# A change to a kernel

A Trainium2 kernel in raw Bass. Each change is traced through the code before it is run; then its result is given, and at the end why.

## The inputs

From the reference program:

~~~python
kernel_name = 'mk_decoder_preln_d1_seqx_r8_05e152'
~~~

The reference program's inputs, by name, type and shape:

~~~text
x: float32 [32, 128, 128]
ctx_1024: float32 [32, 128, 128]
L0_attn_w_qkv: float32 [384, 128]
L0_attn_w_out: float32 [128, 128]
L0_xattn_Wq: float32 [128, 128]
L0_xattn_bq: float32 [128]
L0_xattn_Wk: float32 [128, 128]
L0_xattn_bk: float32 [128]
L0_xattn_Wv: float32 [128, 128]
L0_xattn_bv: float32 [128]
L0_xattn_Wo: float32 [128, 128]
L0_xattn_bo: float32 [128]
L0_ffn_gate_w: float32 [128, 8]
L0_ffn_w1: float32 [8, 128, 512]
L0_ffn_w2: float32 [8, 512, 128]
~~~

## The kernel

This version passes the check below. Parts that the changes do not touch are left out, as marked.

~~~python
import math
from itertools import zip_longest
import numpy as np
import concourse.bass as bass
from concourse import mybir
P = 128
B = 32
HEADS, HD = 16, 8
BLK = 32
NBLK = P // BLK
G = 4
NG = HEADS // G
WIN = 2 * BLK
CHUNKS = 2 * NG
VD = HD + 1
VROW = G * VD
HALF = NG // 2
SELF_WINDOW, CROSS_WINDOW = 32, 16
SCALE = 1.0 / math.sqrt(HD)
EPS = 1e-5
MASKED = -1e30
E, F, TOPK = 8, 512, 2
FC = F // P
TOKENS = B * P
CAP = TOKENS + P
ROW = P + 4
BLOCKS = (TOKENS * TOPK + E * (P - 1)) // P
U = 8
C_IDENT = 0
C_COS = C_IDENT + P
C_SIN = C_COS + P
C_MASKS = C_SIN + P
C_HEAD = C_MASKS + 4 * WIN
C_BEFORE = C_HEAD + G
C_IOTA = C_BEFORE + P
C_ROWNO = C_IOTA + E
C_REGION = C_ROWNO + 1
C_END = C_REGION + E
BLOCK_ORDER = (0, 2, 1, 3)
def shape_constants():
    c = np.zeros((P, C_END), np.float32)
    c[:, C_IDENT:C_IDENT + P] = np.eye(P)
    inv = (1.0 / np.float32(10000.0) ** (np.arange(0, HD, 2, dtype=np.float32) / np.float32(HD))).astype(np.float32)
    ang = (np.arange(P, dtype=np.float32)[:, None] * inv[None, :]).astype(np.float32)
    cos, sin = np.cos(ang).astype(np.float32), np.sin(ang).astype(np.float32)
    feat = np.arange(P) % HD
    cosT = cos.T[feat % (HD // 2)]
    sinT = sin.T[feat % (HD // 2)] * np.where(feat < HD // 2, -1.0, 1.0)[:, None]
    c[:, C_COS:C_COS + P], c[:, C_SIN:C_SIN + P] = cosT, sinT
    for first in range(2):
        for q in range(BLK):
            for k in range(WIN):
                key, at = k - BLK, q
                if first and key < 0:
                    own, cross = False, k < min(at + 1, CROSS_WINDOW - 1 - at)
                else:
                    own = key <= at and at - key < SELF_WINDOW
                    cross = key <= at and at - key < CROSS_WINDOW and (not first or key - (at - CROSS_WINDOW + 1) <= at)
                for n, allowed in enumerate((own, cross)):
                    c[q::BLK, C_MASKS + (2 * n + first) * WIN + k] = 0.0 if allowed else MASKED
    for p in range(P):
        c[p, C_HEAD + (p // HD) % G] = 1.0
        c[p, C_BEFORE + p + 1:C_BEFORE + P] = 1.0
        c[p, C_IOTA:C_IOTA + E] = np.arange(E)
        c[p, C_ROWNO] = p
        c[p, C_REGION:C_REGION + E] = np.arange(E) * CAP
    return c
def build(nc, x_in, ctxT_in, consts_in, wself_in, wcross_in, cols_in, rows_in, gate_in, w1_in, w2_in, out):
    from contextlib import ExitStack
    F32, BF16, I32, U32 = mybir.dt.float32, mybir.dt.bfloat16, mybir.dt.int32, mybir.dt.uint32
    ALU, ACT, AX = mybir.AluOpType, mybir.ActivationFunctionType, mybir.AxisListType
    ctx = ExitStack()
    with ctx:
        def sb(name, shape, dt=F32):
            return ctx.enter_context(nc.sbuf_tensor(name, shape, dt))
        def pb(name):
            return ctx.enter_context(nc.psum_tensor(name, [P, 512], F32))
        def sem(name):
            return ctx.enter_context(nc.semaphore(name))
        sent = nc.dram_tensor("sent_rows", [(E + 1) * CAP, ROW], F32, kind="Internal").ap()
        results = nc.dram_tensor("expert_results", [TOPK * TOKENS, P], F32, kind="Internal").ap()
        x = sb("x", [P, B * P])
        consts = sb("consts", [P, C_END])
        wself = sb("wself", [P, 6 * P])
        wcross = sb("wcross", [P, 4 * P])
        cols = sb("cols", [P, 2])
        rows = sb("rows", [P, 2 * P])
        gate = sb("gate", [P, E])
        w1 = sb("w1", [P, E * F])
        w2 = sb("w2", [P, E * F])
# ... lines 91 to 95 left out
        stats = sb("stats", [P, 2, 6])
        mean_var = sb("mean_var", [P, 2, 2])
# ... lines 98 to 100 left out
        rstd = sb("rstd", [P, 2])
        xn = sb("xn", [P, 2, P])
        xnT = sb("xnT", [P, 2, P])
        ctxT = sb("ctxT", [P, 2, P])
        turned_cos = sb("turned_cos", [P, 2, P])
        turned_sin = sb("turned_sin", [P, 2, P])
        qk = sb("qk", [P, 2, P])
        k_heads = sb("k_heads", [P, G, BLK + P])
        shift = sb("shift", [P, HEADS], BF16)
        probs = sb("probs", [P, 2, 2, HEADS // 2, BLK])
# ... lines 111 to 117 left out
        p_scores = ctx.enter_context(nc.psum_tensor("p_scores", [P, HEADS, P], F32))
        p_probsT, p_qk, p_v_bank, p_att_bank = pb("p_probsT"), pb("p_qk"), pb("p_v_bank"), pb("p_att_bank")
        p_v, p_xT, p_x3T, p_bvo = [p_v_bank[:, i * P:(i + 1) * P] for i in range(4)]
# ... lines 121 to 161 left out
        CH = 4
# ... lines 163 to 165 left out
        s_moe_w = sem("expert_weights_loaded")
        s_const = sem("constants_made")
        s_zero = sem("buffers_cleared")
        s_ctx = [sem(f"ctx_loaded{i}") for i in range(2)]
        s_stats, s_mv, s_ve, s_rstd = sem("stats_made"), sem("mean_var_made"), sem("var_eps_made"), sem("rstd_made")
        s_xn, s_xTraw, s_xT = sem("xn_made"), sem("xT_in_psum"), sem("xT_made")
        s_bo = sem("bo_added")
        s_qkraw, s_rot, s_qk = sem("qk_in_psum"), sem("rotary_parts"), sem("qk_made")
        s_spread = sem("qk_spread")
        s_scores, s_max, s_shifted = sem("scores_made"), sem("max_made"), sem("scores_shifted")
        s_rows_w, s_bvo, s_bvo_sb, s_bias = sem("bias_rows_loaded"), sem("bv_out_in_psum"), sem("bv_out_made"), sem("out_bias_made")
        s_probs, s_pTraw, s_pT = sem("probs_made"), sem("probsT_in_psum"), sem("probsT_made")
# ... lines 178 to 194 left out
        block = ctx.enter_context(nc.Block())
        def cv(at, n):
            return consts[:, at:at + n]
        def x_of(n):
            return x[:, bass.ts(n, P)]
        ident = cv(C_IDENT, P)
        def natural(tile):
            return tile.rearrange("p (lo hi k) -> p hi lo k", lo=2, k=BLK)
        def group_cols(tile, g):
            return tile.rearrange("p (r g d) -> p r g d", g=G, d=HD)[:, :, g, :]
        FIRST = -5
        TURN = 4
        LOOP_FROM = (2, 8)
        LAST = (B, B + 5)
        def emit(*steps_at_once):
            for _ in zip_longest(*steps_at_once):
                pass
        def attend(eng, self_step, cross_step):
            def looped(step, first, loop_from, end):
                turns = (B - 5 - loop_from) // TURN
                for c in range(first, loop_from):
                    emit(step(0, c))
                with eng.Fori(0, turns) as h:
                    for c in range(loop_from, loop_from + TURN):
                        emit(step(h, c))
                for c in range(loop_from + TURN * turns, end):
                    emit(step(0, c))
            looped(self_step, FIRST, LOOP_FROM[0], B + FIRST)
            eng.wait_ge(s_w, 16 * 4)
            for c in range(B + FIRST, LAST[0] + 1):
                emit(self_step(0, c), cross_step(0, c - B))
            looped(cross_step, LAST[0] + 1 - B, LOOP_FROM[1], LAST[1] + 1)
        def runs(h, c, lead):
            return not isinstance(h, int) or 0 <= c + lead < B
        def wait(eng, s, value):
            if not isinstance(value, int) or value > 0:
                eng.wait_ge(s, value)
        def plain(eng):
            eng.sem_inc(s_plain, 1)
        POOL_CHUNKS = (2, 5)
        DVE_CHUNKS = tuple(t for t in range(B // CH) if t not in POOL_CHUNKS)
        def add_results(eng, compute, chunks, s_added):
            for m, t in enumerate(chunks):
                part = x[:, t * CH * P:(t + 1) * CH * P].rearrange("p (b d) -> p b d", d=P)
                eng.wait_ge(s_read[t], 16)
                for k in range(TOPK):
                    if k:
                        eng.wait_ge(s_added, TOPK * m + k)
                    compute.tensor_tensor(part, part, back[:, t, :, k, :], ALU.add).then_inc(s_added, 1)
        def send_pads(eng, experts):
            eng.wait_ge(s_pads, 3)
            for e in experts:
                first = eng.value_load(region_end[0:1, e:e + 1], min_val=e * CAP, max_val=(e + 1) * CAP - P)
                eng.dma_start(sent[bass.ds(first, P), :], pad_row[:, :]).then_inc(s_padsent, 16)
        @block.sync
        def _(sp):
            xv = x_in.rearrange("b s d -> s b d")
            xs = x[:, :].rearrange("p (b d) -> p b d", d=P)
            sp.dma_start(xs[:, 0:4, :], xv[:, 0:4, :]).then_inc(s_x[0], 16)
            sp.dma_start(wself[:, :], wself_in).then_inc(s_wself, 16)
            for b in (4, 11, 18, 25):
                sp.dma_start(xs[:, b:b + 7, :], xv[:, b:b + 7, :]).then_inc(s_x[1], 16)
            sp.dma_start(w1[:, :], w1_in).then_inc(s_moe_w, 16)
            sp.dma_start(w2[:, :], w2_in).then_inc(s_moe_w, 16)
            for slot in range(2):
                sp.dma_start(ctxT[:, slot, :], ctxT_in[slot]).then_inc(s_ctx[slot], 16)
            sp.wait_ge(s_pads, 2)
            sp.dma_start(sent[E * CAP:E * CAP + P, :], pad_row[:, :]).then_inc(s_padsent, 16)
            with sp.Fori(1, B // 2) as h:
              for slot in range(2):
                  sp.wait_ge(s_vraw, 2 * h + (B + slot - 1))
                  sp.dma_start(ctxT[:, slot, :], ctxT_in[bass.ds(2 * h + slot, 1)].rearrange("o p t -> (o p) t")).then_inc(s_ctx[slot], 16)
            send_pads(sp, range(E // 2))
            for slot in range(U):
                sp.wait_ge(s_back[slot], 16 * len(range(slot, BLOCKS, U)))
            rv = results.rearrange("(s t n) d -> s t (n d)", s=P, t=B // CH)
            ov = out.rearrange("b s d -> s b d")
            for t in range(B // CH):
                sp.dma_start(back[:, t, :, :, :].rearrange("p b k d -> p (b k d)"), rv[:, t, :]).then_inc(s_read[t], 16)
            for t in range(B // CH):
                if t in POOL_CHUNKS:
                    sp.wait_ge(s_sum_pool, TOPK * (POOL_CHUNKS.index(t) + 1))
                else:
                    sp.wait_ge(s_sum, TOPK * (DVE_CHUNKS.index(t) + 1))
                sp.dma_start(ov[:, t * CH:(t + 1) * CH, :], xs[:, t * CH:(t + 1) * CH, :]).then_inc(s_out, 16)
            sp.wait_ge(s_out, 16 * (B // CH))
        def attention(kind):
            base = B * kind
            own = kind == 0
            w = wself if own else wcross
            wq, wqr, wk, wkr, wv, wo = (
                [w[:, i * P:(i + 1) * P] for i in range(6)] if own
                else [w[:, 0:P], None, w[:, P:2 * P], None, w[:, 2 * P:3 * P], w[:, 3 * P:4 * P]])
            def exists(h, c, lead):
                return not isinstance(h, int) or 0 <= base + c + lead < 2 * B
            def folds_bias(h, c):
                return not own and isinstance(h, int) and c == FIRST
            def pe_step(h, c):
                def at(lead):
                    return TURN * h + (c + lead)
                def count(lead):
                    return TURN * h + (c + lead + base)
                def v_bank_read():
                    if isinstance(h, int) and base + c == B + FIRST + 1:
                        nc.tensor.wait_ge(s_bvo_sb, 1)
                    if exists(h, c, 1):
                        wait(nc.tensor, s_v, count(1) + 1)
                    if exists(h, c, 2) and isinstance(h, int):
                        wait(nc.tensor, s_xT, count(2) + 1)
                if runs(h, c, 1):
                    n = count(1)
                    wait(nc.tensor, s_probs, 2 * n)
                    nc.tensor.wait_ge(s_spread, n + 1)
                    plain(nc.tensor)
# ... lines 309 to 320 left out
                                                      start=False, stop=False, skip_group_check=True)
                        mm.then_inc(s_scores, 1)
                yield
                if runs(h, c, 2):
                    n = count(2)
                    nc.tensor.wait_ge(s_xT, n + 1)
                    if not runs(h, c, 1):
                        wait(nc.tensor, s_qk, n)
                    tokens = xnT[:, (c + 2) % 2, :]
                    if own:
                        nc.tensor.matmul(p_qk[:, 0:P], wq, tokens, start=True, stop=True)
                        nc.tensor.matmul(p_qk[:, P:2 * P], wk, tokens, start=True, stop=True)
                        nc.tensor.matmul(p_qk[:, 2 * P:3 * P], wqr, tokens, start=True, stop=True)
                        nc.tensor.matmul(p_qk[:, 3 * P:4 * P], wkr, tokens, start=True, stop=True).then_inc(s_qkraw, 1)
                    else:
                        slot = (c + 2) % 2
                        nc.tensor.matmul(p_qk[:, 0:P], wq, tokens, start=True, stop=True)
                        nc.tensor.wait_ge(s_ctx[slot], 8 * TURN * h + 16 * ((c + 2) // 2 + 1))
                        nc.tensor.matmul(p_qk[:, P:2 * P], wk, natural(ctxT[:, slot, :]), start=True, stop=True).then_inc(s_qkraw, 1)
                yield
                if runs(h, c, -1):
                    n = count(-1)
                    nc.tensor.wait_ge(s_att, n + 1)
                    nc.tensor.transpose(p_attT, att[:, :], ident).then_inc(s_aTraw, 1)
                yield
                if runs(h, c, 0):
# ... lines 347 to 383 left out
                if not own and runs(h, c, -2):
                    n = at(-2)
                    if not runs(h, c, 2):
                        v_bank_read()
                    nc.tensor.wait_ge(s_xn3, n + 1)
                    nc.tensor.transpose(p_x3T, xn3[:, (c - 2) % 4, :], ident).then_inc(s_x3Traw, 1)
                if runs(h, c, 3):
                    n = count(3)
                    if not runs(h, c, 2):
                        v_bank_read()
                    nc.tensor.wait_ge(s_xn, n + 1)
                    nc.tensor.transpose(p_xT, xn[:, (c + 3) % 2, :], ident).then_inc(s_xTraw, 1)
                if folds_bias(h, c):
                    v_bank_read()
                    nc.tensor.matmul(p_bvo, bvcol[:, 0:1].to_broadcast([P, P]), wo, start=True, stop=True).then_inc(s_bvo, 1)
                yield
                if runs(h, c, 0):
# ... lines 401 to 417 left out
            def turn_probs(half):
                for i in range(CHUNKS // 2):
                    ks, r = i // 2, i % 2
                    mm = nc.tensor.transpose(p_probsT[:, i * P:(i + 1) * P],
                                             probs[:, half, ks, r * G:(r + 1) * G, :].rearrange("p g k -> p (g k)"), ident)
                return mm
            def act_step(h, c):
                def at(lead):
                    return TURN * h + (c + lead)
                def count(lead):
                    return TURN * h + (c + lead + base)
                def v_bank_written():
                    if isinstance(h, int) and base + c == B + FIRST:
                        nc.scalar.wait_ge(s_bvo, 1)
                    if exists(h, c, 2):
                        wait(nc.scalar, s_vraw, count(2) + 1)
                    if exists(h, c, 3):
                        wait(nc.scalar, s_xTraw, count(3) + 1)
                    if not own and runs(h, c, -2):
                        nc.scalar.wait_ge(s_x3Traw, at(-2) + 1)
                def copy_probsT(half):
                    n = count(0)
                    nc.scalar.wait_ge(s_pTraw, 2 * n + 1 + half)
                    nc.scalar.copy(probsT[:, 4 * half:4 * half + 4, :],
                                   p_probsT[:, :].rearrange("p (m q) -> p m q", q=P)).then_inc(s_pT, 1)
                def exponent(half):
                    n = count(1)
                    nc.scalar.wait_ge(s_shifted, 2 * n + 1 + half)
                    nc.scalar.activation(probs[:, half, :, :, :].rearrange("p s h k -> p h s k"),
                                         p_scores[:, half * 8:half * 8 + 8, 0:WIN].rearrange("p h (s k) -> p h s k", s=2),
                                         ACT.Exp, scale=SCALE).then_inc(s_probs, 1)
                if not own and runs(h, c, 2):
                    n = count(2)
                    nc.scalar.wait_ge(s_qkraw, n + 1)
                    nc.scalar.activation(qk[:, 1, :], p_qk[:, P:2 * P], ACT.Identity, bias=cols[:, 1:2])
                    nc.scalar.activation(qk[:, 0, :], p_qk[:, 0:P], ACT.Identity, bias=cols[:, 0:1]).then_inc(s_qk, 1)
                yield
                if runs(h, c, -1):
                    n = count(-1)
                    nc.scalar.wait_ge(s_aTraw, n + 1)
                    nc.scalar.copy(attT[:, :], p_attT).then_inc(s_aT, 1)
                yield
                if runs(h, c, 0):
# ... lines 461 to 468 left out
                if runs(h, c, 1):
                    exponent(1)
                yield
                if runs(h, c, 3):
                    n = count(3)
                    v_bank_written()
                    nc.scalar.copy(xnT[:, (c + 3) % 2, :], p_xT).then_inc(s_xT, 1)
                if not own and runs(h, c, -2):
                    if not runs(h, c, 3):
                        v_bank_written()
                    nc.scalar.copy(x3T[:, :], p_x3T).then_inc(s_x3T, 1)
                if runs(h, c, 2):
                    n = count(2)
                    slot = (c + 2) % 4
                    if not runs(h, c, 3):
                        v_bank_written()
                    if n_is_first(n):
                        nc.scalar.wait_ge(s_zero, 6)
# ... lines 487 to 497 left out
            def pool_step(h, c):
                def count(lead):
                    return TURN * h + (c + lead + base)
# ... lines 501 to 504 left out
                if runs(h, c, 2):
# ... lines 506 to 508 left out
                    nc.gpsimd.tensor_tensor(k_heads[:, :, BLK:], qk[:, 1:2, :].to_broadcast([P, G, P]),
                                            cv(C_HEAD, G).unsqueeze(2).to_broadcast([P, G, P]), ALU.mult).then_inc(s_spread, 1)
                if not own and (not isinstance(h, int) or c <= B):
                    route_pool(h, c, [c - 6])
                yield
                if not own and runs(h, c, 4):
                    nc.gpsimd.wait_ge(s_xn, count(4) + 1)
                    nc.gpsimd.tensor_tensor(x_of(TURN * h + (c + 4)), x_of(TURN * h + (c + 4)), rows[:, P:2 * P], ALU.add).then_inc(s_bo, 1)
                yield
                if runs(h, c, 5) or (not own and runs(h, c, -1)):
                    n = count(5)
                    both = 1 if own else 2
                    nc.gpsimd.wait_ge(s_mv, n + 1)
                    if exists(h, c, 4):
                        wait(nc.gpsimd, s_xn, n)
                    if not own and runs(h, c, -2):
                        nc.gpsimd.wait_ge(s_xn3, TURN * h + (c - 1))
                    nc.gpsimd.tensor_tensor(var_eps[:, 0:both], mean_var[:, 0:both, 1:2].squeeze(2),
                                            eps[:, 0:1].to_broadcast([P, both]), ALU.add).then_inc(s_ve, 1)
                    nc.gpsimd.wait_ge(s_ve, n + 1)
                    nc.gpsimd.tensor_tensor(rstd[:, 0:both], var_eps[:, 0:both], minus_half[:, 0:1].to_broadcast([P, both]), ALU.pow).then_inc(s_rstd, 1)
                if not own and isinstance(h, int) and c >= B and c % 2 == 0:
                    route_pool(h, c, [c - 5] if c == B else [c - 6, c - 5])
            def add_result(h, c):
                if runs(h, c, -1):
                    n = TURN * h + (c - 1 + base)
                    nc.vector.wait_ge(s_proj, n + 1)
                    if not own:
                        nc.vector.wait_ge(s_bo, n - base + 1)
                    nc.vector.tensor_tensor(x_of(TURN * h + (c - 1)), x_of(TURN * h + (c - 1)), p_proj, ALU.add).then_inc(s_res, 1)
            def normalise(h, c):
                norm_now, norm3_now = runs(h, c, 4), not own and runs(h, c, -2)
                if norm_now or norm3_now:
                    n = TURN * h + (c + 4 + base)
                    nc.vector.wait_ge(s_rstd, n + 1)
                    if norm_now:
                        if not runs(h, c, 1):
                            wait(nc.vector, s_xTraw, n - 1)
                        nc.vector.tensor_scalar(xn[:, c % 2, :], x_of(TURN * h + (c + 4)), mean_var[:, 0, 0:1], rstd[:, 0:1],
                                                    ALU.subtract, ALU.mult).then_inc(s_xn, 1)
                    if norm3_now:
                        wait(nc.vector, s_rows, TURN * h + (c - 5))
                        nc.vector.tensor_scalar(xn3[:, (c - 2) % 4, :], x_of(TURN * h + (c - 2)), mean_var[:, 1, 0:1], rstd[:, 1:2],
                                                    ALU.subtract, ALU.mult).then_inc(s_xn3, 1)
            def turn_qk(h, c):
                if not runs(h, c, 2):
                    return
                n = TURN * h + (c + 2 + base)
                nc.vector.wait_ge(s_qkraw, n + 1)
                pq = p_qk[:, :].rearrange("p (t f k) -> p t f k", t=2, f=2)
                nc.vector.tensor_tensor(turned_cos[:, :, :], pq[:, 0], cv(C_COS, P).unsqueeze(1).to_broadcast([P, 2, P]), ALU.mult)
                nc.vector.tensor_tensor(turned_sin[:, :, :], pq[:, 1], cv(C_SIN, P).unsqueeze(1).to_broadcast([P, 2, P]), ALU.mult).then_inc(s_rot, 1)
                nc.vector.wait_ge(s_rot, n + 1)
                nc.vector.tensor_tensor(qk[:, :, :], turned_cos[:, :, :], turned_sin[:, :, :], ALU.add).then_inc(s_qk, 1)
            def dve_step(h, c):
                def at(lead):
                    return TURN * h + (c + lead)
                def count(lead):
                    return TURN * h + (c + lead + base)
                if runs(h, c, 1):
                    n = count(1)
                    for half in range(2):
                        nc.vector.wait_ge(s_scores, 2 * n + 1 + half)
                        nc.vector.tensor_reduce(shift[:, half * 8:half * 8 + 8], p_scores[:, half * 8:half * 8 + 8, 0:WIN],
                                                AX.X, ALU.max).then_inc(s_max, 1)
                yield
                if own:
                    turn_qk(h, c)
                add_result(h, c)
                normalise(h, c)
                if not own:
                    route_dve_bank(h, c)
                    route_dve(h, c)
                yield
                if runs(h, c, 5) or (not own and runs(h, c, -1)):
                    n = count(5)
                    if isinstance(h, int):
                        wait(nc.vector, s_rstd, n)
                    if runs(h, c, 5):
                        if own and isinstance(h, int) and c == -1:
                            nc.vector.wait_ge(s_x[1], 64)
                        if isinstance(h, int):
                            plain(nc.vector)
                        nc.vector.bn_stats(stats[:, 0, :], x_of(at(5))).then_inc(s_stats, 1)
                    if not own and runs(h, c, -1):
                        nc.vector.wait_ge(s_res, count(-1) + 1)
                        plain(nc.vector)
                        nc.vector.bn_stats(stats[:, 1, :], x_of(at(-1))).then_inc(s_st3, 1)
                    if runs(h, c, 5):
                        nc.vector.wait_ge(s_stats, n + 1)
                        plain(nc.vector)
                        a = nc.vector.bn_aggr(mean_var[:, 0, :], stats[:, 0, :])
                    if not own and runs(h, c, -1):
                        nc.vector.wait_ge(s_st3, at(-1) + 1)
                        plain(nc.vector)
                        a = nc.vector.bn_aggr(mean_var[:, 1, :], stats[:, 1, :])
                    a.then_inc(s_mv, 1)
                yield
                if runs(h, c, 0):
                    n = count(0)
                    nc.vector.wait_ge(s_attraw, n + 1)
                    heads = p_att.rearrange("p (h v) -> p h v", v=VD)
                    nc.vector.reciprocal(inv_sum[:, :, :], heads[:, :, HD:VD]).then_inc(s_inv, 1)
                    nc.vector.wait_ge(s_inv, n + 1)
                    nc.vector.tensor_tensor(att[:, :].rearrange("p (h d) -> p h d", d=HD), heads[:, :, 0:HD],
                                            inv_sum[:, :, :].to_broadcast([P, HEADS, HD]), ALU.mult).then_inc(s_att, 1)
            return pe_step, act_step, pool_step, dve_step
        def n_is_first(n):
            return isinstance(n, int) and n == 0
        CHOOSE_STEPS, PLACE_STEPS = 6, 8
        def choosing(h, c):
            if c % 2 == 0 and runs(h, c, -4):
                return True, TURN // 2 * h + (c - 4) // 2
            return False, None
        def placing(h, c):
            if c % 2 == 1 and runs(h, c, -5):
                return True, TURN // 2 * h + (c - 5) // 2
            return False, None
# ... lines 627 to 648 left out
        def route_bank(eng, h, c):
            now, pair = choosing(h, c)
            if now:
                eng.wait_ge(s_choose, CHOOSE_STEPS * pair + 1)
            now, pair = placing(h, c)
            if now:
                eng.wait_ge(s_begun, pair + 1)
        def route_act(h, c):
            if runs(h, c, -2):
                n = TURN * h + (c - 2)
                nc.scalar.wait_ge(s_x3Traw, n + 1)
                wait(nc.scalar, s_gate, n)
                nc.scalar.copy(x3T[:, :], p_x3T).then_inc(s_x3T, 1)
        def fill_rows(h, c):
            if runs(h, c, -4):
                n = TURN * h + (c - 4)
                t = c % 4
                if not isinstance(h, int) or c - 4 >= 4:
                    nc.scalar.wait_ge(s_sent[t], 32 * h + 32 * ((c - 4) // 4))
                nc.scalar.wait_ge(s_xn3, n + 1)
                nc.scalar.copy(row[:, t, :, 0:P], xn3[:, t:t + 1, :].to_broadcast([P, TOPK, P])).then_inc(s_rows, 1)
        def ratio_act(h, c):
            now, pair = choosing(h, c)
            if now:
                nc.scalar.wait_ge(s_choose, CHOOSE_STEPS * pair + 3)
                wait(nc.scalar, s_place, PLACE_STEPS * pair - PLACE_STEPS + 4)
                for t in range(2):
                    a = nc.scalar.activation(ratio[:, t, :], top[:, t, 0:1], ACT.Exp, bias=top[:, t, 1:2], scale=-1.0)
                a.then_inc(s_ratio, 1)
        def route_pool(h, c, tiles):
            for tile in tiles:
                if isinstance(h, int) and not 0 <= tile < B:
                    continue
                t = tile % 4
                nc.gpsimd.wait_ge(s_slot, TURN // 2 * h + tile // 2 + 1)
                nc.gpsimd.wait_ge(s_rows, TURN * h + tile + 1)
                plain(nc.gpsimd)
                for k in range(TOPK):
                    nc.gpsimd.indirect_dma_start(out=sent, out_offset=bass.IndirectOffsetOnAxis(ap=slot_u[:, t, k:k + 1], axis=0),
                                                 in_=row[:, t, k, :], in_offset=None).then_inc(s_sent[t], 16)
        def route_dve_bank(h, c):
            V = nc.vector
            now, pair = choosing(h, c)
            if now:
                V.wait_ge(s_gate, 2 * pair + 2)
                V.tensor_copy(logits[:, :, :], p_logits.rearrange("p (t e) -> p t e", t=2)).then_inc(s_choose, 1)
            now, pair = placing(h, c)
            if now:
                V.wait_ge(s_placed, pair + 1)
                wait(V, s_begun, pair)
                V.tensor_tensor(place[:, :, :], begin[:, :].unsqueeze(1).to_broadcast([P, 2 * TOPK, E]),
                                p_place[:, 0:2 * TOPK * E].rearrange("p (g e) -> p g e", e=E), ALU.add).then_inc(s_place, 1)
                V.wait_ge(s_place, PLACE_STEPS * pair + 1)
                V.tensor_tensor(begin[:, :], begin[:, :], p_total, ALU.add).then_inc(s_begun, 1)
        def route_dve(h, c):
            V = nc.vector
            now, pair = choosing(h, c)
            if now:
                def done(op):
                    op.then_inc(s_choose, 1)
                def needs(j):
                    V.wait_ge(s_choose, CHOOSE_STEPS * pair + j)
                needs(1)
                wait(V, s_ratio, pair)
                plain(V)
                done(V.max(top[:, 0, :], logits[:, 0, :]))
                done(V.max(top[:, 1, :], logits[:, 1, :]))
                needs(3)
                plain(V)
                done(V.max_index(top_at[:, 0, :], top[:, 0, :], logits[:, 0, :]))
                done(V.max_index(top_at[:, 1, :], top[:, 1, :], logits[:, 1, :]))
                needs(5)
                done(V.tensor_copy(top_atf[:, :, :], top_at[:, :, 0:TOPK]))
                needs(6)
                wait(V, s_placed, pair)
                V.tensor_tensor(onehot[:, 0:2 * TOPK, :], cv(C_IOTA, E).unsqueeze(1).to_broadcast([P, 2 * TOPK, E]),
                                top_atf[:, :, :].rearrange("p t k -> p (t k)").unsqueeze(2).to_broadcast([P, 2 * TOPK, E]),
                                ALU.is_equal).then_inc(s_onehot, 1)
            now, pair = placing(h, c)
            if now:
                def done(op):
                    op.then_inc(s_place, 1)
                def needs(j):
                    V.wait_ge(s_place, PLACE_STEPS * pair + j)
                V.wait_ge(s_ratio, pair + 1)
                done(V.tensor_scalar(ratio1[:, :, :], ratio[:, :, :], 1.0, None, ALU.add))
                half = slice((c - 5) % 4, (c - 5) % 4 + 2)
                if not isinstance(h, int) or c - 5 >= 4:
                    for t in range(half.start, half.stop):
                        V.wait_ge(s_sent[t], 32 * h + 32 * ((c - 5) // 4))
                needs(2)
                done(V.reciprocal(row[:, half, 0, P:P + 1], ratio1[:, :, :]))
                needs(3)
                done(V.tensor_tensor(row[:, half, 1, P:P + 1], row[:, half, 0, P:P + 1], ratio[:, :, :], ALU.mult))
                needs(1)
                V.wait_ge(s_onehot, pair + 1)
                done(V.tensor_tensor(mine[:, :, :], place[:, :, :], onehot[:, 0:2 * TOPK, :], ALU.mult))
                done(V.tensor_copy(row[:, half, :, P + 1:P + 2].squeeze(3), result_no[:, :, :]))
                needs(5)
                done(V.tensor_reduce(slot_f[:, :], mine[:, :, :], AX.X, ALU.add))
                needs(6)
                done(V.tensor_scalar(result_no[:, :, :], result_no[:, :, :], float(2 * TOPK), None, ALU.add))
                needs(8)
                V.tensor_copy(slot_u[:, half, :].rearrange("p t k -> p (t k)"), slot_f[:, :]).then_inc(s_slot, 1)
        def route_table():
            V = nc.vector
            count = [0]
            def chain(op):
                op.then_inc(s_table, 1)
                count[0] += 1
                V.wait_ge(s_table, count[0])
# ... lines 760 to 782 left out
        def table_pe():
            nc.tensor.wait_ge(s_block, 1)
            for which in range(2):
                mm = nc.tensor.matmul(p_block[0:1, which * P:(which + 1) * P], block_f[:, which:which + 1], ident, start=True, stop=True)
            mm.then_inc(s_blockT, 1)
        LEAD = 6
# ... lines 789 to 801 left out
        def block_there(h, c, lead):
            return not isinstance(h, int) or 0 <= c + lead < BLOCKS
        def table_at(which, i):
            return block_tab[0:1, which, bass.ds(i, 1)]
# ... lines 806 to 829 left out
        def first_row(i):
            return nc.scalar.value_load(table_at(1, i), min_val=0, max_val=E * CAP)
        def read_rows(h, c, lead, first=None):
            slot = (c + lead) % U
            n = U * h + (c + lead)
            if not isinstance(h, int) or c + lead >= U:
                nc.scalar.wait_ge(s_y, n + 1 - U)
            if first is None:
                first = first_row(n)
            nc.scalar.dma_start(got[:, slot, :], sent[bass.ds(first, P), :]).then_inc(s_got[slot], 16)
# ... lines 840 to 864 left out
            def col(lead):
                if c + lead not in cols:
                    cols[c + lead] = nc.vector.value_load(table_at(0, n + lead), min_val=0, max_val=(E - 1) * F)
                return cols[c + lead]
# ... lines 869 to 884 left out
        def expert_pool(h, c, _):
            n = U * h + c
            if block_there(h, c, -1):
                slot = (c - 1) % U
                nc.gpsimd.wait_ge(s_y, n)
                plain(nc.gpsimd)
                nc.gpsimd.indirect_dma_start(out=results, out_offset=bass.IndirectOffsetOnAxis(ap=result_at[:, slot:slot + 1], axis=0),
                                             in_=weighted[:, slot, :], in_offset=None,
                                             bounds_check=TOPK * TOKENS - 1, oob_is_err=False).then_inc(s_back[slot], 16)
        kinds = [attention(0), attention(1)]
        @block.tensor
        def _(pe):
            pe.wait_ge(s_consts, 16)
            pe.wait_ge(s_wself, 16)
            pe.wait_ge(s_const, 8)
            pe.wait_ge(s_zero, 10)
            attend(pe, kinds[0][0], kinds[1][0])
            pe.wait_ge(s_slot, B // 2)
            table_pe()
            expert_steps(pe, expert_pe)
# ... lines 905 to 934 left out
        def _(dve):
# ... lines 936 to 962 left out
            route_table()
            dve.wait_ge(s_moe_w, 32)
            dve.wait_ge(s_tab, 1)
            expert_steps(dve, expert_dve)
            add_results(dve, nc.vector, DVE_CHUNKS, s_sum)
def laid_out(i):
    f = lambda a: np.asarray(a)
    qkv, wo = f(i["L0_attn_w_qkv"]), f(i["L0_attn_w_out"])
    half = np.arange(P).reshape(HEADS, 2, HD // 2)[:, ::-1].reshape(-1)
    q, k, v = qkv[0:P], qkv[P:2 * P], qkv[2 * P:]
    order = np.concatenate([np.arange(b * BLK, (b + 1) * BLK) for b in BLOCK_ORDER])
    c = np.ascontiguousarray
    return {
        "x_in": c(f(i["x"])),
        "ctxT_in": c(f(i["ctx_1024"])[:, order].transpose(0, 2, 1)),
        "consts_in": shape_constants(),
        "wself_in": c(np.concatenate([q.T, q[half].T, k.T, k[half].T, v.T, wo.T], axis=1)),
        "wcross_in": c(np.concatenate([f(i["L0_xattn_W" + s]).T for s in "qkvo"], axis=1)),
        "cols_in": c(np.stack([f(i["L0_xattn_bq"]), f(i["L0_xattn_bk"])], axis=1)),
        "rows_in": c(np.concatenate([f(i["L0_xattn_bv"]), f(i["L0_xattn_bo"])])),
        "gate_in": c(f(i["L0_ffn_gate_w"])),
        "w1_in": c(f(i["L0_ffn_w1"]).transpose(1, 0, 2).reshape(P, E * F)),
        "w2_in": c(f(i["L0_ffn_w2"]).reshape(E, FC, P, P).transpose(2, 0, 1, 3).reshape(P, E * F)),
    }
def kernel(**inputs):
    import concourse.bacc as _bacc
    from concourse.bass_utils import run_bass_kernel_spmd as _run
    nc = _bacc.Bacc("TRN2", target_bir_lowering=False, num_devices=1)
    arrays = laid_out(inputs)
    args = [nc.dram_tensor(n, a.shape, mybir.dt.from_np(a.dtype), kind="ExternalInput").ap() for n, a in arrays.items()]
    out = nc.dram_tensor("out", (B, P, P), mybir.dt.float32, kind="ExternalOutput").ap()
    build(nc, *args, out)
    r = _run(nc, [arrays], core_ids=[0])
    return r.results[0]["out"]
~~~

## The check

Each version is built for the chip and then run in the instruction-level simulator with its race detector on. The run must end, and the outputs must be finite and agree with the reference within bounds. A version can fail by a data race, a semaphore race, a deadlock, NaN or inf, wrong values, a read of memory that it has not written, or a refusal by the build. The simulator fills memory that was never written with NaN and refuses most reads of bytes that still belong to an earlier tile.

## Change 1, to the kernel above

~~~diff
--- before.py
+++ after.py
@@ -37,13 +37,14 @@
 C_REGION = C_ROWNO + 1
 C_END = C_REGION + E
 BLOCK_ORDER = (0, 2, 1, 3)
+SELF_ORDER = (np.arange(HEADS)[:, None, None] * HD + np.arange(HD // 2)[None, :, None] + np.arange(2)[None, None, :] * (HD // 2)).reshape(-1)
 def shape_constants():
     c = np.zeros((P, C_END), np.float32)
     c[:, C_IDENT:C_IDENT + P] = np.eye(P)
     inv = (1.0 / np.float32(10000.0) ** (np.arange(0, HD, 2, dtype=np.float32) / np.float32(HD))).astype(np.float32)
     ang = (np.arange(P, dtype=np.float32)[:, None] * inv[None, :]).astype(np.float32)
     cos, sin = np.cos(ang).astype(np.float32), np.sin(ang).astype(np.float32)
-    feat = np.arange(P) % HD
+    feat = SELF_ORDER % HD
     cosT = cos.T[feat % (HD // 2)]
     sinT = sin.T[feat % (HD // 2)] * np.where(feat < HD // 2, -1.0, 1.0)[:, None]
     c[:, C_COS:C_COS + P], c[:, C_SIN:C_SIN + P] = cosT, sinT
@@ -81,7 +82,7 @@
         results = nc.dram_tensor("expert_results", [TOPK * TOKENS, P], F32, kind="Internal").ap()
         x = sb("x", [P, B * P])
         consts = sb("consts", [P, C_END])
-        wself = sb("wself", [P, 6 * P])
+        wself = sb("wself", [P, 4 * P])
         wcross = sb("wcross", [P, 4 * P])
         cols = sb("cols", [P, 2])
         rows = sb("rows", [P, 2 * P])
@@ -104,6 +105,8 @@
         ctxT = sb("ctxT", [P, 2, P])
         turned_cos = sb("turned_cos", [P, 2, P])
         turned_sin = sb("turned_sin", [P, 2, P])
+        raw = sb("raw", [P, 2, 2, P])
+        swapped = sb("swapped", [P, 2, 2, P])
         qk = sb("qk", [P, 2, P])
         k_heads = sb("k_heads", [P, G, BLK + P])
         shift = sb("shift", [P, HEADS], BF16)
@@ -171,6 +174,8 @@
         s_xn, s_xTraw, s_xT = sem("xn_made"), sem("xT_in_psum"), sem("xT_made")
         s_bo = sem("bo_added")
         s_qkraw, s_rot, s_qk = sem("qk_in_psum"), sem("rotary_parts"), sem("qk_made")
+        s_raw = sem("qk_copied")
+        s_swap = [sem(f"qk_swapped{i}") for i in range(2)]
         s_spread = sem("qk_spread")
         s_scores, s_max, s_shifted = sem("scores_made"), sem("max_made"), sem("scores_shifted")
         s_rows_w, s_bvo, s_bvo_sb, s_bias = sem("bias_rows_loaded"), sem("bv_out_in_psum"), sem("bv_out_made"), sem("out_bias_made")
@@ -203,6 +208,7 @@
         def group_cols(tile, g):
             return tile.rearrange("p (r g d) -> p r g d", g=G, d=HD)[:, :, g, :]
         FIRST = -5
+        SELF_FIRST = -6
         TURN = 4
         LOOP_FROM = (2, 8)
         LAST = (B, B + 5)
@@ -219,7 +225,7 @@
                         emit(step(h, c))
                 for c in range(loop_from + TURN * turns, end):
                     emit(step(0, c))
-            looped(self_step, FIRST, LOOP_FROM[0], B + FIRST)
+            looped(self_step, SELF_FIRST, LOOP_FROM[0], B + FIRST)
             eng.wait_ge(s_w, 16 * 4)
             for c in range(B + FIRST, LAST[0] + 1):
                 emit(self_step(0, c), cross_step(0, c - B))
@@ -254,12 +260,15 @@
             sp.dma_start(wself[:, :], wself_in).then_inc(s_wself, 16)
             for b in (4, 11, 18, 25):
                 sp.dma_start(xs[:, b:b + 7, :], xv[:, b:b + 7, :]).then_inc(s_x[1], 16)
-            sp.dma_start(w1[:, :], w1_in).then_inc(s_moe_w, 16)
-            sp.dma_start(w2[:, :], w2_in).then_inc(s_moe_w, 16)
             for slot in range(2):
                 sp.dma_start(ctxT[:, slot, :], ctxT_in[slot]).then_inc(s_ctx[slot], 16)
             sp.wait_ge(s_pads, 2)
             sp.dma_start(sent[E * CAP:E * CAP + P, :], pad_row[:, :]).then_inc(s_padsent, 16)
+            with sp.Fori(0, B // 2) as h:
+                for slot in range(2):
+                    sp.wait_ge(s_raw, 2 * h + (slot + 1))
+                    for odd in range(2):
+                        sp.dma_start(swapped[odd::2, slot, :, :], raw[1 - odd::2, slot, :, :]).then_inc(s_swap[slot], 16)
             with sp.Fori(1, B // 2) as h:
               for slot in range(2):
                   sp.wait_ge(s_vraw, 2 * h + (B + slot - 1))
@@ -281,10 +290,9 @@
         def attention(kind):
             base = B * kind
             own = kind == 0
+            ahead = 1 if own else 0
             w = wself if own else wcross
-            wq, wqr, wk, wkr, wv, wo = (
-                [w[:, i * P:(i + 1) * P] for i in range(6)] if own
-                else [w[:, 0:P], None, w[:, P:2 * P], None, w[:, 2 * P:3 * P], w[:, 3 * P:4 * P]])
+            wq, wk, wv, wo = [w[:, i * P:(i + 1) * P] for i in range(4)]
             def exists(h, c, lead):
                 return not isinstance(h, int) or 0 <= base + c + lead < 2 * B
             def folds_bias(h, c):
@@ -299,8 +307,8 @@
                         nc.tensor.wait_ge(s_bvo_sb, 1)
                     if exists(h, c, 1):
                         wait(nc.tensor, s_v, count(1) + 1)
-                    if exists(h, c, 2) and isinstance(h, int):
-                        wait(nc.tensor, s_xT, count(2) + 1)
+                    if isinstance(h, int) and (runs(h, c, 3) if own else exists(h, c, 2)):
+                        wait(nc.tensor, s_xT, count(2 + ahead) + 1)
                 if runs(h, c, 1):
                     n = count(1)
                     wait(nc.tensor, s_probs, 2 * n)
@@ -321,22 +329,22 @@
                                                       start=False, stop=False, skip_group_check=True)
                         mm.then_inc(s_scores, 1)
                 yield
-                if runs(h, c, 2):
+                if own and runs(h, c, 3):
+                    n = count(3)
+                    nc.tensor.wait_ge(s_xT, n + 1)
+                    wait(nc.tensor, s_raw, n)
+                    tokens = xnT[:, (c + 3) % 2, :]
+                    nc.tensor.matmul(p_qk[:, 0:P], wq, tokens, start=True, stop=True)
+                    nc.tensor.matmul(p_qk[:, P:2 * P], wk, tokens, start=True, stop=True).then_inc(s_qkraw, 1)
+                if not own and runs(h, c, 2):
                     n = count(2)
                     nc.tensor.wait_ge(s_xT, n + 1)
                     if not runs(h, c, 1):
                         wait(nc.tensor, s_qk, n)
-                    tokens = xnT[:, (c + 2) % 2, :]
-                    if own:
-                        nc.tensor.matmul(p_qk[:, 0:P], wq, tokens, start=True, stop=True)
-                        nc.tensor.matmul(p_qk[:, P:2 * P], wk, tokens, start=True, stop=True)
-                        nc.tensor.matmul(p_qk[:, 2 * P:3 * P], wqr, tokens, start=True, stop=True)
-                        nc.tensor.matmul(p_qk[:, 3 * P:4 * P], wkr, tokens, start=True, stop=True).then_inc(s_qkraw, 1)
-                    else:
-                        slot = (c + 2) % 2
-                        nc.tensor.matmul(p_qk[:, 0:P], wq, tokens, start=True, stop=True)
-                        nc.tensor.wait_ge(s_ctx[slot], 8 * TURN * h + 16 * ((c + 2) // 2 + 1))
-                        nc.tensor.matmul(p_qk[:, P:2 * P], wk, natural(ctxT[:, slot, :]), start=True, stop=True).then_inc(s_qkraw, 1)
+                    slot = (c + 2) % 2
+                    nc.tensor.matmul(p_qk[:, 0:P], wq, xnT[:, slot, :], start=True, stop=True)
+                    nc.tensor.wait_ge(s_ctx[slot], 8 * TURN * h + 16 * ((c + 2) // 2 + 1))
+                    nc.tensor.matmul(p_qk[:, P:2 * P], wk, natural(ctxT[:, slot, :]), start=True, stop=True).then_inc(s_qkraw, 1)
                 yield
                 if runs(h, c, -1):
                     n = count(-1)
@@ -387,12 +395,12 @@
                         v_bank_read()
                     nc.tensor.wait_ge(s_xn3, n + 1)
                     nc.tensor.transpose(p_x3T, xn3[:, (c - 2) % 4, :], ident).then_inc(s_x3Traw, 1)
-                if runs(h, c, 3):
-                    n = count(3)
+                if runs(h, c, 3 + ahead):
+                    n = count(3 + ahead)
                     if not runs(h, c, 2):
                         v_bank_read()
                     nc.tensor.wait_ge(s_xn, n + 1)
-                    nc.tensor.transpose(p_xT, xn[:, (c + 3) % 2, :], ident).then_inc(s_xTraw, 1)
+                    nc.tensor.transpose(p_xT, xn[:, (c + 3 + ahead) % 2, :], ident).then_inc(s_xTraw, 1)
                 if folds_bias(h, c):
                     v_bank_read()
                     nc.tensor.matmul(p_bvo, bvcol[:, 0:1].to_broadcast([P, P]), wo, start=True, stop=True).then_inc(s_bvo, 1)
@@ -431,8 +439,9 @@
                         nc.scalar.wait_ge(s_bvo, 1)
                     if exists(h, c, 2):
                         wait(nc.scalar, s_vraw, count(2) + 1)
-                    if exists(h, c, 3):
-                        wait(nc.scalar, s_xTraw, count(3) + 1)
+                    if runs(h, c, 3 + ahead) or (own and c == B - 3):
+                        lead = 3 + ahead if runs(h, c, 3 + ahead) else 3
+                        wait(nc.scalar, s_xTraw, count(lead) + 1)
                     if not own and runs(h, c, -2):
                         nc.scalar.wait_ge(s_x3Traw, at(-2) + 1)
                 def copy_probsT(half):
@@ -446,6 +455,14 @@
                     nc.scalar.activation(probs[:, half, :, :, :].rearrange("p s h k -> p h s k"),
                                          p_scores[:, half * 8:half * 8 + 8, 0:WIN].rearrange("p h (s k) -> p h s k", s=2),
                                          ACT.Exp, scale=SCALE).then_inc(s_probs, 1)
+                if own and isinstance(h, int) and c == 1:
+                    nc.scalar.dma_start(w1[:, :], w1_in).then_inc(s_moe_w, 16)
+                    nc.scalar.dma_start(w2[:, :], w2_in).then_inc(s_moe_w, 16)
+                if own and runs(h, c, 3):
+                    n = count(3)
+                    nc.scalar.wait_ge(s_qkraw, n + 1)
+                    wait(nc.scalar, s_qk, n - 1)
+                    nc.scalar.copy(raw[:, (c + 3) % 2, :, :].rearrange("p t k -> p (t k)"), p_qk[:, 0:2 * P]).then_inc(s_raw, 1)
                 if not own and runs(h, c, 2):
                     n = count(2)
                     nc.scalar.wait_ge(s_qkraw, n + 1)
@@ -469,18 +486,17 @@
                 if runs(h, c, 1):
                     exponent(1)
                 yield
-                if runs(h, c, 3):
-                    n = count(3)
+                if runs(h, c, 3 + ahead):
                     v_bank_written()
-                    nc.scalar.copy(xnT[:, (c + 3) % 2, :], p_xT).then_inc(s_xT, 1)
+                    nc.scalar.copy(xnT[:, (c + 3 + ahead) % 2, :], p_xT).then_inc(s_xT, 1)
                 if not own and runs(h, c, -2):
-                    if not runs(h, c, 3):
+                    if not runs(h, c, 3 + ahead):
                         v_bank_written()
                     nc.scalar.copy(x3T[:, :], p_x3T).then_inc(s_x3T, 1)
                 if runs(h, c, 2):
                     n = count(2)
                     slot = (c + 2) % 4
-                    if not runs(h, c, 3):
+                    if not runs(h, c, 3 + ahead):
                         v_bank_written()
                     if n_is_first(n):
                         nc.scalar.wait_ge(s_zero, 6)
@@ -515,11 +531,11 @@
                     nc.gpsimd.wait_ge(s_xn, count(4) + 1)
                     nc.gpsimd.tensor_tensor(x_of(TURN * h + (c + 4)), x_of(TURN * h + (c + 4)), rows[:, P:2 * P], ALU.add).then_inc(s_bo, 1)
                 yield
-                if runs(h, c, 5) or (not own and runs(h, c, -1)):
-                    n = count(5)
+                if runs(h, c, 5 + ahead) or (not own and runs(h, c, -1)):
+                    n = count(5 + ahead)
                     both = 1 if own else 2
                     nc.gpsimd.wait_ge(s_mv, n + 1)
-                    if exists(h, c, 4):
+                    if exists(h, c, 4 + ahead):
                         wait(nc.gpsimd, s_xn, n)
                     if not own and runs(h, c, -2):
                         nc.gpsimd.wait_ge(s_xn3, TURN * h + (c - 1))
@@ -537,14 +553,14 @@
                         nc.vector.wait_ge(s_bo, n - base + 1)
                     nc.vector.tensor_tensor(x_of(TURN * h + (c - 1)), x_of(TURN * h + (c - 1)), p_proj, ALU.add).then_inc(s_res, 1)
             def normalise(h, c):
-                norm_now, norm3_now = runs(h, c, 4), not own and runs(h, c, -2)
+                norm_now, norm3_now = runs(h, c, 4 + ahead), not own and runs(h, c, -2)
                 if norm_now or norm3_now:
-                    n = TURN * h + (c + 4 + base)
+                    n = TURN * h + (c + 4 + ahead + base)
                     nc.vector.wait_ge(s_rstd, n + 1)
                     if norm_now:
                         if not runs(h, c, 1):
                             wait(nc.vector, s_xTraw, n - 1)
-                        nc.vector.tensor_scalar(xn[:, c % 2, :], x_of(TURN * h + (c + 4)), mean_var[:, 0, 0:1], rstd[:, 0:1],
+                        nc.vector.tensor_scalar(xn[:, (c + ahead) % 2, :], x_of(TURN * h + (c + 4 + ahead)), mean_var[:, 0, 0:1], rstd[:, 0:1],
                                                     ALU.subtract, ALU.mult).then_inc(s_xn, 1)
                     if norm3_now:
                         wait(nc.vector, s_rows, TURN * h + (c - 5))
@@ -554,10 +570,10 @@
                 if not runs(h, c, 2):
                     return
                 n = TURN * h + (c + 2 + base)
-                nc.vector.wait_ge(s_qkraw, n + 1)
-                pq = p_qk[:, :].rearrange("p (t f k) -> p t f k", t=2, f=2)
-                nc.vector.tensor_tensor(turned_cos[:, :, :], pq[:, 0], cv(C_COS, P).unsqueeze(1).to_broadcast([P, 2, P]), ALU.mult)
-                nc.vector.tensor_tensor(turned_sin[:, :, :], pq[:, 1], cv(C_SIN, P).unsqueeze(1).to_broadcast([P, 2, P]), ALU.mult).then_inc(s_rot, 1)
+                slot = (c + 2) % 2
+                nc.vector.wait_ge(s_swap[slot], 16 * TURN * h + 32 * ((c + 2) // 2 + 1))
+                nc.vector.tensor_tensor(turned_cos[:, :, :], raw[:, slot, :, :], cv(C_COS, P).unsqueeze(1).to_broadcast([P, 2, P]), ALU.mult)
+                nc.vector.tensor_tensor(turned_sin[:, :, :], swapped[:, slot, :, :], cv(C_SIN, P).unsqueeze(1).to_broadcast([P, 2, P]), ALU.mult).then_inc(s_rot, 1)
                 nc.vector.wait_ge(s_rot, n + 1)
                 nc.vector.tensor_tensor(qk[:, :, :], turned_cos[:, :, :], turned_sin[:, :, :], ALU.add).then_inc(s_qk, 1)
             def dve_step(h, c):
@@ -580,21 +596,21 @@
                     route_dve_bank(h, c)
                     route_dve(h, c)
                 yield
-                if runs(h, c, 5) or (not own and runs(h, c, -1)):
-                    n = count(5)
+                if runs(h, c, 5 + ahead) or (not own and runs(h, c, -1)):
+                    n = count(5 + ahead)
                     if isinstance(h, int):
                         wait(nc.vector, s_rstd, n)
-                    if runs(h, c, 5):
-                        if own and isinstance(h, int) and c == -1:
+                    if runs(h, c, 5 + ahead):
+                        if own and isinstance(h, int) and c == -2:
                             nc.vector.wait_ge(s_x[1], 64)
                         if isinstance(h, int):
                             plain(nc.vector)
-                        nc.vector.bn_stats(stats[:, 0, :], x_of(at(5))).then_inc(s_stats, 1)
+                        nc.vector.bn_stats(stats[:, 0, :], x_of(at(5 + ahead))).then_inc(s_stats, 1)
                     if not own and runs(h, c, -1):
                         nc.vector.wait_ge(s_res, count(-1) + 1)
                         plain(nc.vector)
                         nc.vector.bn_stats(stats[:, 1, :], x_of(at(-1))).then_inc(s_st3, 1)
-                    if runs(h, c, 5):
+                    if runs(h, c, 5 + ahead):
                         nc.vector.wait_ge(s_stats, n + 1)
                         plain(nc.vector)
                         a = nc.vector.bn_aggr(mean_var[:, 0, :], stats[:, 0, :])
@@ -968,7 +984,6 @@
 def laid_out(i):
     f = lambda a: np.asarray(a)
     qkv, wo = f(i["L0_attn_w_qkv"]), f(i["L0_attn_w_out"])
-    half = np.arange(P).reshape(HEADS, 2, HD // 2)[:, ::-1].reshape(-1)
     q, k, v = qkv[0:P], qkv[P:2 * P], qkv[2 * P:]
     order = np.concatenate([np.arange(b * BLK, (b + 1) * BLK) for b in BLOCK_ORDER])
     c = np.ascontiguousarray
@@ -976,7 +991,7 @@
         "x_in": c(f(i["x"])),
         "ctxT_in": c(f(i["ctx_1024"])[:, order].transpose(0, 2, 1)),
         "consts_in": shape_constants(),
-        "wself_in": c(np.concatenate([q.T, q[half].T, k.T, k[half].T, v.T, wo.T], axis=1)),
+        "wself_in": c(np.concatenate([q[SELF_ORDER].T, k[SELF_ORDER].T, v.T, wo.T], axis=1)),
         "wcross_in": c(np.concatenate([f(i["L0_xattn_W" + s]).T for s in "qkvo"], axis=1)),
         "cols_in": c(np.stack([f(i["L0_xattn_bq"]), f(i["L0_xattn_bk"])], axis=1)),
         "rows_in": c(np.concatenate([f(i["L0_xattn_bv"]), f(i["L0_xattn_bo"])])),
~~~

### Trace

1. Hunks in order.
   - `SELF_ORDER` is added and `feat` is permuted, which alters the cos and sin rows of `consts`.
   - `wself` shrinks from 6P to 4P columns.
   - `raw` and `swapped`, each `[P,2,2,P]`, are new, with semaphores `s_raw` and `s_swap[2]`.
   - `SELF_FIRST = -6` makes the self loop start one step earlier.
   - SP loses the w1/w2 loads and gains a 16-trip loop of swapping DMAs.
   - `ahead` is added and the weights are unpacked four ways.
   - PE: self q/k matmuls move to lead 3 and the xT transpose to lead 4; `v_bank_read` changes.
   - ACT: `v_bank_written` changes, w1/w2 loads are issued at c == 1, p_qk is copied to `raw`, and the xnT copy moves to lead 4.
   - Pool: rstd moves to lead 6.
   - DVE: xn moves to lead 5, stats to lead 6, and `turn_qk` reads `raw` and `swapped`.
   - Host: `half` is dropped and `wself_in` is reordered.

2. Values. Per head, `SELF_ORDER` gives 0,4,1,5,2,6,3,7, so partners sit on partitions 2m and 2m+1. `swapped[odd::2] <- raw[1 - odd::2]` puts odd rows in even places for odd=0 and the reverse for odd=1. A row with feat < 4 receives its feat+4 partner times -sin, as the old `q[half]` product did. q and k share one order within each head, so dot products are unchanged, and `C_HEAD` depends only on `p // HD`. v and wo are unpermuted. Values agree.

3. Legality and space. The DMAs step two partitions in dim 0 only, with rows `[2,P]` on both sides and no cast, so the later-dim partition warning does not apply. The ACT copy reads PSUM and writes fp32 SBUF. DVE inputs all start at partition 0. SBUF growth is 4096 - 1024 = 3072 bytes per partition; the large printed tiles (x, w1, w2 at 16 KiB each) leave wide room. Three semaphores are added.

4. Trip ranges. The self steps run c = -6..1, then the loop from 2 with turns = 25 // 4 = 6 covers 2..25, then 26, then 27..32 beside cross. Does lead 6 overrun inside the loop, where `runs` is always true? The last is 25 + 6 = 31, the final batch. At c = 26 `runs(…,6)` tests 32 and is false. First stats are n=0 at c=-6, xn 0 at -5, transpose 0 at -4, q/k 0 at -3, turn 0 at -2, scores 0 at -1. `x_of(4)` is first read at c=-2, where the moved `s_x[1] >= 64` stands.

5. p_qk. PE writes n after `wait(s_raw, n)`, so the copy of n-1 is out of the bank. ACT reads after `s_qkraw >= n+1`, attached to the second matmul; TensorE completes matmuls in order. At the handover, cross n'=0 (c=30) waits `s_qk >= 32`; that needs the swap of 31, issued after `s_raw` 32. No bank overlap.

6. raw and swapped. ACT writes `raw` slot n%2 after `s_qk >= n-1`, meaning the add for n-2 finished. Before that add DVE waited for both swaps of n-2 and read both tiles. SP issues the DMA for n after `s_raw >= 2h+slot+1 = n+1`, hence also after those reads. n=0 and 1 need no wait; n=2 waits 1. WAR and RAW close through these waits.

7. `s_swap` counts. Can a mixture of two DMAs in flight meet the wait early? Per slot, n = slot + 2m brings 32. The wait is `64*h + 32*((c+2)//2+1)`: c=-2 gives 32; c=0 gives 64; in the loop c=2, h=0 (n=4) gives 96; h=5, c=5 (n=27, m=13) gives 320 + 128 = 448 = 32*14. At c=29 (n=31) it is 512 = 32*16. The next pair cannot start until the former was consumed, so only the full sum of both DMAs meets each wait.

8. Does DVE now overwrite `qk` too early? The old `turn_qk` waited `s_qkraw`, which came after scores of c+1 on PE; that ordering is gone because q/k now runs a step ahead. But `dve_step` first waits `s_scores >= 2*(c+1)+1` and then `+2`. PE waited `s_spread >= n+1` before those scores, so Pool's read of `qk[:,1]` is also finished. The removed order is replaced. The inner score matmuls are partly left out, but the second wait covers both halves.

9. xn and xnT. xn for c+5 reuses the slot of c+3, transposed at PE step c-1, before scores c+1 that DVE awaited; for early steps `s_xTraw >= n-1` covers it. Cross xn 32 at c=28 waits 31, covering batch 30 in the same slot. xnT for c+4 reuses c+2's slot: `s_vraw >= count(2)+1` orders the v matmul, and the q/k matmul for c+2 came earlier still on PE.

10. v bank, steady state. Before v of c+2, PE has `s_v >= c+2` and `s_xT >= c+4` (from q/k at lead 3 in loops). ACT reads xT of c+4 and v of c+2 only after both PE writes of step c. No PE write meets an ACT read.

11. v bank at the join.
    - c=27: self transposes 31, cross folds the bias; ACT waits `s_bvo`, `s_vraw` 30, `s_xTraw` 32.
    - c=28: PE waits `s_v` 30 and `s_xT` 32, writes v30; cross transposes nothing.
    - c=29: v31, then the cross transpose of 32. Might ACT read v31 during it? `own and c == B - 3` makes lead 3, so `s_xTraw >= 33`. Closed.
    - c=30: cross v waits `s_v` 32 and `s_xT` 33.

12. Statistics. Pool at c=-5 writes rstd 1 after `s_xn >= 1`. Cross's first (c=27) waits `s_mv` 33 and `s_xn` 32, met by xn 31 made at c=26. DVE stats at c wait `s_rstd >= c+6`, made by Pool at c-1; in loops, normalise has waited the same value.

13. Cycles. Raw n=c+3 needs qk c+1, made at DVE step c-1. Turn c+2 needs raw c+2, made at ACT step c-1. PE scores c+1 need spread c+1 from Pool step c-1. All point backwards.
    - SP sits at `s_pads >= 2` before the swaps. Its increments are left out; this wait already stood before cross ctxT loads, so it cannot come from after attention, yet now it must also precede self turns. A setup memset of `pad_row` fits; the printed lines show no conflict.
    - The ctxT loop starts after `s_raw` 32, around c=28, before n'=2 is needed at c'=0.

14. w1/w2. ACT issues both once: c == 1 with integer h occurs only before the loop. `s_moe_w` still totals 32 before the DVE wait. In the left-out PE lines the v matmul must name its own xnT slot; nothing printed contradicts that.

15. Forecast: a pass. The riskiest access is the DVE write of `qk` after its `s_qkraw` wait went; `nc.vector.wait_ge(s_scores, 2 * n + 1 + half)` closes it. Residual risk lies in left-out lines: where `s_pads` is raised, and whether the hidden v matmul reuses a changed name.

Verdict before the run: it passes the check (chance of passing: 83 in 100).

### Result

The version passed the check.

## Why change 1 passed

A near version deadlocked:

~~~text
DeadlockException: Deadlock detected!
simulate(): machine quiescent with 45 timeline(s) still parked — deadlock:
  core 0 I-1432: parked on SemWait { wait: SyncWait { sync_type: semaphore, id: 116, ant_name: Some("xT_made"), wait_mode: sem_ge_imm, wait_value: Some(33), wait_reg: None }, receive_overhead_ns: 29 }
  core 0 I-4890: parked on SemWait { wait: SyncWait { sync_type: semaphore, id: 135, ant_name: Some("v_in_psum"), wait_mode: sem_ge_imm, wait_value: Some(32), wait_reg: None }, receive_overhead_ns: 4 }
[cut]
~~~

From that version to this one:

~~~diff
--- before.py
+++ after.py
@@ -308,5 +308,5 @@
                     if exists(h, c, 1):
                         wait(nc.tensor, s_v, count(1) + 1)
-                    if exists(h, c, 2 + ahead) and isinstance(h, int):
+                    if isinstance(h, int) and (runs(h, c, 3) if own else exists(h, c, 2)):
                         wait(nc.tensor, s_xT, count(2 + ahead) + 1)
                 if runs(h, c, 1):
~~~

The easiest place to break was the join at c=29, where PE runs the self step and then cross step c'=-3. Self `v_bank_read` guards the write of v31. With `ahead` = 1, the near version's `exists(h, c, 2 + ahead)` tests 32 against 2 * B = 64 and is true, so PE waits for `s_xT` >= 32 + 1 = 33. That count needs the transpose of batch 32, which the cross step at c'=-3 issues later on the same PE queue, so the wait can never be met.

The message fits: one instruction is parked on `xT_made` at 33, likely PE, and another on `v_in_psum` at 32, likely ACT's wait for v31 (`count(2) + 1` = 32 at c=29). The message names no engine.

This version uses `runs(h, c, 3) if own`. At c=28 it tests 31 and waits for 32, a transpose already issued at c=27. At c=29 it tests 32 < 32, false, and the wait is gone. Nothing is lost: the q/k matmul at c=28 already waited `s_xT` >= 32, and ACT at c=29 waits `s_xTraw` >= 33 through `own and c == B - 3`, so it does not read v31 while PE transposes batch 32. The deciding rule comes from the code: a wait must not need an increment queued behind it on its own engine.

The trace in hindsight. The forecast was right. Step 11 decided it: its counts at c=27, 28, 29 and 30 hold on recount, and it found ACT's `s_xTraw >= 33`. It left out the condition that keeps PE from waiting for `s_xT` 33 before v31 at c=29, the very point where the near version stopped. Step 13, "All point backwards", examined raw, turn and spread, and did not test this wait. 

Steps 13 and 14 rested on left-out lines: where `s_pads` is raised, and which xnT slot the hidden v matmul reads. The pass settles both for the simulator, and nothing about the chip.

To carry over. When one pipeline stage is moved a step earlier in only one of two phases that overlap on an in-order engine queue, recompute each wait's count for the last trips at the join. Check that the awaited increment does not depend on an instruction the same queue issues later.
